# A change to a kernel

A Trainium2 kernel in Tile for eight cores. Each change is traced through the code before it is run; then its result is given, and at the end why.

## The inputs

From the reference program:

~~~python
kernel_name = 'mk_decoder_postln_d1_seqx_r8_7327cc'
~~~

The reference program's inputs, by name, type and shape, before any split over the cores:

~~~text
x: bfloat16 [4, 256, 128]
ctx_1024: bfloat16 [4, 1601, 128]
fside_BxSxS2_0: bfloat16 [4, 256, 1601]
mask_Bx1x1xS2_ff0: bfloat16 [4, 1, 1, 1601]
L0_attn_Wqkv: bfloat16 [384, 128]
L0_attn_Wo: bfloat16 [128, 128]
L0_xattn_Wq: bfloat16 [4, 128, 16, 64]
L0_xattn_Wk: bfloat16 [4, 128, 16, 64]
L0_xattn_Wv: bfloat16 [4, 128, 16, 64]
L0_xattn_Wo: bfloat16 [4, 16, 64, 128]
L0_xattn_Wth: bfloat16 [4, 1, 32]
L0_xattn_bth: bfloat16 [4, 32]
L0_xattn_Wto: bfloat16 [4, 32, 1]
L0_xattn_bto: bfloat16 [4, 1]
L0_xattn_Wf1: bfloat16 [4, 128, 512]
L0_xattn_bf1: bfloat16 [4, 512]
L0_xattn_Wf2: bfloat16 [4, 512, 128]
L0_xattn_bf2: bfloat16 [4, 128]
L0_ffn_Wg: bfloat16 [8, 128]
L0_ffn_W1: bfloat16 [8, 256, 128]
L0_ffn_W2: bfloat16 [8, 128, 256]
L0_ffn_W3: bfloat16 [8, 256, 128]
~~~

## The kernel

This version passes the check below.

~~~python
import math
import numpy as np
import ml_dtypes
import concourse.bass as bass
import concourse.tile as tile
from concourse import mybir
from concourse.kernels.custom_comms.mesh import tile_mesh_allgather_device, tile_mesh_alltoall_device
BF = mybir.dt.bfloat16
F16 = mybir.dt.float16
F32 = mybir.dt.float32
U16 = mybir.dt.uint16
AF = mybir.ActivationFunctionType
ALU = mybir.AluOpType
AX = mybir.AxisListType
EN = mybir.EngineType
GROUPS = [list(range(8))]
L = 4
NT = 13
T2 = 1601
TL = [128] * 12 + [65]
BA = ("core_a", "core_b")
ALL = ("core_a", "core_b", "hbm")
NACT0 = 11
NPOOL0 = 0
NACT = 2
def input_shard_spec():
    return {
        "x": (BA, None, None),
        "ctx_1024": (BA, None, None),
        "fside_BxSxS2_0": (BA, "hbm", None),
        "mask_Bx1x1xS2_ff0": (BA, None, None, None),
        "L0_ffn_Wg": (ALL, None),
        "L0_xattn_Wq": (None, None, ALL, None),
        "L0_xattn_Wk": (None, None, ALL, None),
        "L0_xattn_Wv": (None, None, ALL, None),
        "L0_xattn_Wo": (None, ALL, None, None),
        "L0_ffn_W1": (ALL, None, None),
        "L0_ffn_W2": (ALL, None, None),
        "L0_ffn_W3": (ALL, None, None),
    }
def _tables():
    dh = 8
    pos = np.arange(256, dtype=np.float32)
    freqs = np.exp(-math.log(10000.0) * np.arange(0, dh, 2, dtype=np.float32) / dh)
    ang = np.repeat(pos[:, None] * freqs[None, :], 2, axis=-1)
    rope = np.zeros((2, 128, 2, 128), np.float32)
    for h in range(2):
        a = ang[h * 128:(h + 1) * 128].T
        rope[h, :, 0, :] = np.tile(np.cos(a), (16, 1))
        rope[h, :, 1, :] = np.tile(np.sin(a) * np.where(np.arange(8) % 2 == 0, -1.0, 1.0)[:, None], (16, 1))
    cm = np.zeros((2, 128, 2, 128), np.float32)
    for h in range(2):
        for kt in range(2):
            k = kt * 128 + np.arange(128)[:, None]
            q = h * 128 + np.arange(128)[None, :]
            cm[h, :, kt, :] = (k <= q)
    hm = np.zeros((128, 16), np.float32)
    for h in range(16):
        hm[h * 8:(h + 1) * 8, h] = 1.0
    return rope, cm.astype(ml_dtypes.bfloat16), hm
def kernel(tc, ins, outs):
    nc = tc.nc
    V, S, P, T = nc.vector, nc.scalar, nc.gpsimd, nc.tensor
    rope_np, cm_np, hm_np = _tables()
    rope_d = nc.inline_tensor(rope_np, name="rope_tab")
    cm_d = nc.inline_tensor(cm_np, name="causal_tab")
    hm_d = nc.inline_tensor(hm_np, name="head_tab")
    pid = nc.sync.partition_id()
    hsel = nc.sync.snap(pid % 2)
    with tc.sbuf_pool(name="c", bufs=1) as C, tc.sbuf_pool(name="w2", bufs=2) as W2, \
            tc.sbuf_pool(name="wk", bufs=4) as WK, tc.psum_pool(name="ps", bufs=1) as PS:
        def ct(shape, dt, name, tag=None):
            return C.tile(shape, dt, name=name, tag=tag or name)
        def ps_s(shape=(128, 1024), dt=F32):
            return PS.tile(list(shape), dt, name="ps_s", tag="s", bufs=2)
        def ps_m(shape=(128, 512), dt=F32):
            return PS.tile(list(shape), dt, name="ps_m", tag="m", bufs=1)
        x_d = ins["x"]
        xo_b = ct([128, 128], BF, "xo_b")
        xk_b = ct([128, 2, 128], BF, "xk_b")
        wqkv = ct([128, 5, 128], BF, "wqkv", "mine1")
        wo_n = ct([128, 128], BF, "wo_n")
        rope_k = ct([128, 2, 2, 128], F32, "rope_k")
        rope_q = ct([128, 2, 128], F32, "rope_q")
        cmask = ct([128, 2, 128], BF, "cmask")
        hmask = ct([128, 16], F32, "hmask")
        dist = ct([128, T2], BF, "dist", "g2")
        par = ct([128, 3, 128], BF, "par")
        ctxn = ct([128, NT, 128], BF, "ctxn", "g3")
        maskr = ct([16, 128], BF, "maskr")
        wown = [WK.tile([128, L, 128], BF, name=f"wown{i}", tag="p", bufs=7) for i in range(4)]
        eown = WK.tile([128, 6, 128], BF, name="eown", tag="p", bufs=7)
        nc.sync.dma_start(out=dist[:], in_=ins["fside_BxSxS2_0"][0])
        wq_d = ins["L0_attn_Wqkv"]
        for i, nm in enumerate(("L0_xattn_Wth", "L0_xattn_bth", "L0_xattn_Wto")):
            a = ins[nm]
            a = a[:, :].flatten() if len(a.shape) == 2 else a[:, :, :].flatten()
            nc.scalar.dma_start(out=par[:, i, :], in_=a.partition_broadcast(128))
        nc.sync.dma_start(out=wqkv[:, 0:3], in_=wq_d[:, :].rearrange("(t p) d -> p t d", p=128))
        nc.sync.dma_start(out=wqkv[0:128:2, 3:5], in_=wq_d[1:256:2, :].rearrange("(t p) d -> p t d", p=64))
        nc.sync.dma_start(out=wqkv[1:128:2, 3:5], in_=wq_d[0:256:2, :].rearrange("(t p) d -> p t d", p=64))
        nc.sync.dma_start(out=xk_b[:], in_=x_d[0].rearrange("(t p) d -> p t d", p=128))
        for i, nm in enumerate(("Wq", "Wk", "Wv")):
            nc.scalar.dma_start(out=wown[i][:], in_=ins["L0_xattn_" + nm][:, :, :, :].rearrange("l d n h -> d l (n h)"))
        nc.sync.dma_start(out=xo_b[:], in_=x_d[0, bass.ds(hsel * 128, 128), :])
        nc.sync.dma_start(out=rope_q[:], in_=rope_d[bass.ds(hsel, 1)].rearrange("o p c f -> p (o c) f"))
        nc.sync.dma_start(out=rope_k[:], in_=rope_d[:, :, :, :].rearrange("h p c f -> p h c f"))
        nc.sync.dma_start(out=hmask[:], in_=hm_d[:, :])
        nc.sync.dma_start(out=wown[3][:], in_=ins["L0_xattn_Wo"][:, :, :, :].rearrange("l n h d -> (n h) l d"))
        nc.sync.dma_start(out=cmask[:], in_=cm_d[bass.ds(hsel, 1)].rearrange("o p c f -> p (o c) f"))
        nc.sync.dma_start(out=wo_n[:], in_=ins["L0_attn_Wo"][:, :])
        nc.sync.dma_start(out=ctxn[:, 0:12, :], in_=ins["ctx_1024"][0, 0:1536, :].rearrange("(t p) d -> p t d", p=128))
        nc.sync.dma_start(out=ctxn[0:65, 12, :], in_=ins["ctx_1024"][0, 1536:T2, :])
        mk = ins["mask_Bx1x1xS2_ff0"][0, 0, 0, :]
        nc.sync.dma_start(out=eown[:, 0:2, :], in_=ins["L0_ffn_W1"][0].rearrange("(k p) c -> p k c", p=128))
        nc.sync.dma_start(out=eown[:, 2:4, :], in_=ins["L0_ffn_W3"][0].rearrange("(k p) c -> p k c", p=128))
        nc.sync.dma_start(out=eown[:, 4:6, :], in_=ins["L0_ffn_W2"][0].rearrange("c (k h) -> c k h", k=2))
        wf1_t, wf2_t, bf1_t, bf2_t = [[None] * L for _ in range(4)]
        def load_layer(l):
            wf1_t[l] = W2.tile([128, 512], BF, name=f"wf1{l}", tag="wf1")
            nc.sync.dma_start(out=wf1_t[l][:], in_=ins["L0_xattn_Wf1"][l])
            wf2_t[l] = W2.tile([128, 4, 128], BF, name=f"wf2{l}", tag="wf2")
            nc.sync.dma_start(out=wf2_t[l][:], in_=ins["L0_xattn_Wf2"][l].rearrange("(c p) d -> p c d", p=128))
            bf1_t[l] = W2.tile([1, 512], BF, name=f"bf1{l}", tag="bf1")
            bf2_t[l] = W2.tile([1, 128], BF, name=f"bf2{l}", tag="bf2")
            nc.sync.dma_start(out=bf1_t[l][:], in_=ins["L0_xattn_bf1"][l].unsqueeze(0))
            nc.sync.dma_start(out=bf2_t[l][:], in_=ins["L0_xattn_bf2"][l].unsqueeze(0))
        idb = ct([128, 128], BF, "idb")
        idf = ct([128, 128], F32, "idf")
        for t_ in (idb, idf):
            P.memset(t_[:], 0.0)
            P.affine_select(out=t_[:], in_=t_[:], compare_op=ALU.not_equal, fill=1.0, base=0,
                            pattern=[[-1, 128]], channel_multiplier=1)
        P.memset(maskr[:], -1e30)
        nc.sync.dma_start(out=maskr[0:12, :], in_=mk[0:1536].rearrange("(t p) -> t p", p=128))
        nc.sync.dma_start(out=maskr[12:13, 0:65], in_=mk[1536:T2].unsqueeze(0))
        load_layer(0)
        onesf = ct([128, 128], F32, "onesf")
        V.memset(onesf[:], 1.0)
        onesb = ct([128, 128], BF, "onesb")
        V.memset(onesb[:], 1.0)
        half = ct([128, 2], F32, "half")
        V.memset(half[:, 0:1], 0.5)
        V.memset(half[:, 1:2], -0.5)
        tags = ct([128, 32], U16, "tags")
        for r in range(4):
            for e in range(4):
                V.memset(tags[32 * r:32 * r + 32, 8 * e:8 * e + 8], (4 * (3 - e) + r) * 0x1111)
        D = ct([128, NT, 128], F16, "D")
        V.memset(D[:, 12, :], 0.0)
        ve = ct([128, 2, 16, 9], BF, "ve")
        V.memset(ve[:, :, :, 8:9], 1.0)
        m32 = ct([128, 32], F32, "m32")
        V.tensor_add(m32[:], idf[:, 0:32], idf[:, 32:64])
        V.tensor_add(m32[:], m32[:], idf[:, 64:96])
        V.tensor_add(m32[:], m32[:], idf[:, 96:128])
        w_ = par[:, 0, :]
        b_ = par[:, 1, :]
        o_ = par[:, 2, :]
        absw = ct([128, 128], F32, "absw")
        sB = ct([128, 128], F32, "sB")
        stB = ct([128, 128], F32, "stB")
        nstB = ct([128, 128], F32, "nstB")
        gB = ct([128, 128], F32, "gB")
        G = ct([128, 32], F32, "G")
        def params(a):
            V.tensor_scalar(absw[:, a], w_[:, a], -1.0, None, ALU.mult)
            V.tensor_tensor(absw[:, a], absw[:, a], w_[:, a], ALU.max)
            V.tensor_scalar(absw[:, a], absw[:, a], 1e-30, None, ALU.max)
            V.reciprocal(stB[:, a], absw[:, a])
            V.tensor_scalar(sB[:, a], w_[:, a], 0.0, 2.0, ALU.is_ge, ALU.mult)
            V.scalar_tensor_tensor(stB[:, a], stB[:, a], -1.0, b_[:, a], ALU.mult, ALU.mult)
            V.tensor_scalar(sB[:, a], sB[:, a], -1.0, None, ALU.add)
            V.tensor_scalar(stB[:, a], stB[:, a], 60000.0, -60000.0, ALU.min, ALU.max)
            V.tensor_tensor(gB[:, a], absw[:, a], o_[:, a], ALU.mult)
            V.tensor_scalar(nstB[:, a], stB[:, a], -1.0, None, ALU.mult)
            gv = gB[:, a].rearrange("p (a r) -> p r a", r=4)
            for r in range(4):
                P.tensor_copy(G[32 * r:32 * r + 32, a.start // 4:a.stop // 4], gv[32 * r:32 * r + 32, r, :])
        def hinge_weights(l):
            hw = W2.tile([128, 8, 128], F16, name=f"hw{l}", tag="hw")
            P.tensor_tensor(
                hw[:].rearrange("p a (q c) -> p a q c", c=32),
                m32[:].unsqueeze(1).unsqueeze(1).to_broadcast([128, 8, 4, 32]),
                G[:, 8 * l:8 * l + 8].unsqueeze(2).unsqueeze(3).to_broadcast([128, 8, 4, 32]), ALU.mult)
            return hw
        def stats(src):
            st = WK.tile([128, 6], F32, name="st", tag="st")
            V.bn_stats(st[:], src)
            mv = WK.tile([128, 2], F32, name="mv", tag="mv")
            V.bn_aggr(mv[:], st[:])
            return mv
        def layernorm(dst, src, filler=None):
            mv = stats(src)
            ve_ = WK.tile([128, 1], F32, name="ve_", tag="ve_")
            V.tensor_scalar(ve_[:], mv[:, 1:2], 1e-5, None, ALU.add)
            rs = WK.tile([128, 1], F32, name="rs", tag="rs")
            P.tensor_tensor(rs[:], ve_[:], half[:, 1:2], ALU.pow)
            if filler:
                filler()
            V.tensor_scalar(dst, src, mv[:, 0:1], rs[:], ALU.subtract, ALU.mult)
        def norm(dst, src, filler=None):
            mv = stats(src)
            sd = WK.tile([128, 1], F32, name="sd", tag="sd")
            P.tensor_tensor(sd[:], mv[:, 1:2], half[:, 0:1], ALU.pow)
            if filler:
                filler()
            rs = WK.tile([128, 1], F32, name="rs", tag="rs")
            V.tensor_scalar(rs[:], sd[:], 1e-6, None, ALU.add)
            V.reciprocal(rs[:], rs[:])
            V.tensor_scalar(dst, src, mv[:, 0:1], rs[:], ALU.subtract, ALU.mult)
        H = ct([128, 32, NT * 128], F16, "H")
        Df = D[:].rearrange("p a b -> p (a b)")
        def hinge(l, k, eng):
            c = 32 * l + k
            if eng is S:
                S.activation(H[:, k, :], Df, AF.Relu, bias=nstB[:, c:c + 1], scale=sB[:, c:c + 1])
            else:
                n = 4 if eng is P else 1
                w = NT * 128 // n
                for i in range(n):
                    eng.tensor_scalar(H[:, k, w * i:w * i + w], Df[:, w * i:w * i + w], sB[:, c:c + 1], stB[:, c:c + 1],
                                      ALU.mult, ALU.max)
        def banks(l):
            b = ["a0", "a1", "a2", "m"]
            return b if l % 2 == 0 else b[2:] + b[:2]
        class Bias:
            LO = (0, 512, 1024, 1536)
            def __init__(self, l, order, hw):
                self.l, self.order, self.i = l, order, 0
                self.bank, self.left, self.ready = {}, [8] * 4, []
                self.hw, self.tag = hw, banks(l)
                self.E = W2.tile([128, NT, 128], BF, name=f"E{l}", tag="E", bufs=1)
            def fill(self, n):
                while n > 0 and self.i < len(self.order):
                    c, a = self.order[self.i]
                    self.i += 1
                    n -= 1
                    lo = self.LO[c]
                    w = 512 if c < 3 else 128
                    first = c not in self.bank
                    if first:
                        self.bank[c] = PS.tile([128, 512], F32, name=f"bias{c}", tag=self.tag[c])
                    self.left[c] -= 1
                    T.matmul_sparse(self.bank[c][:, 0:w], self.hw[:, a, :], tags[:], H[:, 4 * a:4 * a + 4, lo:lo + w],
                                    start=first, stop=(self.left[c] == 0))
                    if self.left[c] == 0:
                        self.ready.append(c)
            def exps(self):
                for c in self.ready:
                    lo = self.LO[c]
                    w = 512 if c < 3 else 128
                    S.activation(self.E[:].rearrange("p a b -> p (a b)")[:, lo:lo + w], self.bank[c][:, 0:w], AF.Exp,
                                 bias=negm[:, self.l:self.l + 1])
                self.ready = []
        class NoBias:
            def fill(self, n):
                pass
            def exps(self):
                pass
        x = ct([128, 128], F32, "x")
        def xhatT(src, name, B, n, filler=None, filler2=None):
            xh = WK.tile([128, 128], BF, name=name, tag="xh")
            norm(xh[:], src, filler)
            B.fill(n)
            m = ps_s((128, 128), BF)
            T.transpose(m[:], xh[:], idb[:])
            r = WK.tile([128, 128], BF, name=name + "T", tag="xhT")
            if filler2:
                filler2()
            V.tensor_copy(r[:], m[:])
            return r
        def queries(l, xT_, filler=None):
            qt = ct([128, 16, 128], BF, "qt", "g1")
            pqt = ps_s((128, 8, 128))
            for n in range(8):
                T.matmul(pqt[:, n, :], AM[l][:, n // 2, n % 2, :], xT_[:], start=True, stop=True)
            if filler:
                filler()
            V.tensor_copy(qt[:, 0:4, :], pqt[:, 0:4, :])
            S.copy(qt[:, 4:8, :], pqt[:, 4:8, :])
            def fin(j):
                pq2 = PS.tile([128, 4, 128], F32, name="pq2", tag=banks(l)[3])
                for i in range(4):
                    n = 8 + 4 * j + i
                    T.matmul(pq2[:, i, :], AM[l][:, n // 2, n % 2, :], xT_[:], start=True, stop=True)
                V.tensor_copy(qt[:, 8 + 4 * j:12 + 4 * j, :], pq2[:])
            return qt, fin
        def evac(acc, ob, act):
            for i in range(3):
                n = 3 if i < 2 else 2
                rd = WK.tile([128, 3], F32, name="rd", tag="rd")
                V.reciprocal(rd[:, 0:n], acc[i][:, 0:n, 128])
                if i == 1 and act:
                    for j in range(3):
                        S.mul(ob[:, 3 + j, :], acc[i][:, j, 0:128], rd[:, j:j + 1])
                else:
                    V.tensor_tensor(ob[:, 3 * i:3 * i + n, :], acc[i][:, 0:n, 0:128],
                                    rd[:, 0:n].unsqueeze(2).to_broadcast([128, n, 128]), ALU.mult)
        def project(l, hf, oT, py):
            for h in range(8):
                n = 8 * hf + h
                T.matmul(py, oT[:, h, :], AM[l][:, n // 2, 2 + n % 2, :], start=(h == 0), stop=(h == 7))
        def attention(l, qt, fin, E):
            ps, acc = {}, {}
            X = banks(l)
            def front(u):
                hf, t = divmod(u, NT)
                tl = TL[t]
                s = ps_s()
                for j in range(2):
                    T.matmul(s[0:tl, 512 * j:512 * j + 512], ctxT[:, 128 * t:128 * t + tl],
                             qt[:, 8 * hf + 4 * j:8 * hf + 4 * j + 4, :], start=True, stop=True)
                p = WK.tile([128, 8, 128], BF, name="p", tag="p", bufs=7)
                S.activation(p[0:tl].rearrange("p a b -> p (a b)"), s[0:tl, :], AF.Exp)
                ps[u] = p
            def mult(u):
                hf, t = divmod(u, NT)
                tl = TL[t]
                eng = P if (u % 2 == 1 and u < 24) else V
                eng.tensor_tensor(ps[u][0:tl], ps[u][0:tl], E[0:tl, t, :].unsqueeze(1).to_broadcast([tl, 8, 128]), ALU.mult)
            def back(u):
                hf, t = divmod(u, NT)
                tl = TL[t]
                if t == 0:
                    acc[hf] = [PS.tile([128, 3, 129], F32, name=f"acc{i}", tag=X[(i + 3 * hf) % 4]) for i in range(3)]
                for h in range(8):
                    T.matmul(acc[hf][h // 3][:, h % 3, :], ps[u][0:tl, h, :], ctxe[0:tl, t, :],
                             start=(t == 0 and h % 3 == 0), stop=(t == NT - 1), skip_group_check=True)
                del ps[u]
            more = l + 1 < L
            hw = None
            todo = list(range(26)) if more else []
            def hv_(n):
                for _ in range(n):
                    if todo:
                        hinge(l + 1, todo.pop(0), V)
            hv_(2)
            for u in range(2 * NT):
                front(u)
                if u != 16:
                    mult(u)
                if 4 <= u <= 16:
                    back(u - 4)
                elif u >= 18:
                    back(u - 5)
                if u == 16:
                    ob = WK.tile([128, 8, 128], BF, name="ob", tag="ob", bufs=1)
                    evac(acc[0], ob, False)
                    mult(u)
                if u in (3, 6):
                    fin(u // 3 - 1)
                if u == 19:
                    m = PS.tile([128, 8, 128], BF, name="ep", tag=X[2])
                    for h in range(8):
                        T.transpose(m[:, h, :], ob[:, h, :], idb[:])
                    oT = WK.tile([128, 8, 128], BF, name="oT", tag="oT", bufs=1)
                    V.tensor_copy(oT[:, 0:4, :], m[:, 0:4, :])
                    S.copy(oT[:, 4:8, :], m[:, 4:8, :])
                if u == 21:
                    py = PS.tile([128, 128], F32, name="ey", tag=X[2])
                    project(l, 0, oT, py[:])
                    V.tensor_tensor(x[:], x[:], py[:], ALU.add)
                if more and u == 24:
                    hw = hinge_weights(l + 1)
                hv_(0 if u in (0, 3, 15, 16, 17) else (2 if u in (5, 9, 13) else 1))
            hv_(32)
            if more:
                hinge(l + 1, 30, S)
            for u in range(21, 26):
                back(u)
            return acc[1], hw
        todo = {S: list(range(NACT0)), P: [], V: list(range(NACT0 + NPOOL0, 32))}
        for k in range(NACT0, NACT0 + NPOOL0):
            todo[P] += [(k, i) for i in range(8)]
        def hv_(n):
            for _ in range(min(n, len(todo[V]))):
                hinge(0, todo[V].pop(0), V)
        def ha_(n):
            for _ in range(min(n, len(todo[S]))):
                hinge(0, todo[S].pop(0), S)
        def hp_(n):
            for _ in range(min(n, len(todo[P]))):
                k, i = todo[P].pop(0)
                w = NT * 128 // 8
                P.tensor_scalar(H[:, k, w * i:w * i + w], Df[:, w * i:w * i + w], sB[:, k:k + 1], stB[:, k:k + 1],
                                ALU.mult, ALU.max)
        MS = tc.manual_schedule(engines={EN.PE, EN.DVE, EN.Activation, EN.Pool})
        MS.__enter__()
        rmx = ct([128, 800], BF, "rmx", "g5")
        rmn = ct([128, 800], BF, "rmn")
        for (r_, op) in ((rmx, ALU.max), (rmn, ALU.min)):
            V.tensor_tensor(r_[:], dist[:, 0:800], dist[:, 800:1600], op)
        params(slice(0, 32))
        pd = ps_s((128, 16, 128), BF)
        for t in range(NT):
            T.transpose(pd[0:TL[t], t, :], dist[:, 128 * t:128 * t + TL[t]], idb[:])
        V.tensor_copy(D[:, 0:7, :], pd[:, 0:7, :])
        S.copy(D[:, 7:12, :], pd[:, 7:12, :])
        S.copy(D[0:65, 12, :], pd[0:65, 12, :])
        hw0 = hinge_weights(0)
        wqT = ct([128, 5, 128], BF, "wqT")
        xT = ct([128, 3, 128], BF, "xT")
        pt = ps_s((128, 16, 128), BF)
        for i in range(5):
            T.transpose(pt[:, i, :], wqkv[:, i, :], idb[:])
        T.transpose(pt[:, 6, :], xk_b[:, 0, :], idb[:])
        T.transpose(pt[:, 7, :], xk_b[:, 1, :], idb[:])
        S.copy(wqT[:], pt[:, 0:5, :])
        S.copy(xT[:, 1:3, :], pt[:, 6:8, :])
        pt2 = PS.tile([128, 128], BF, name="pt2", tag="a2")
        T.transpose(pt2[:], xo_b[:], idb[:])
        S.copy(xT[:, 0, :], pt2[:])
        pq = PS.tile([128, 4, 128], F32, name="pq", tag="a0")
        pk = PS.tile([128, 2, 256], F32, name="pk", tag="a1")
        xkT = xT[:, 1:3, :].rearrange("p a b -> p (a b)")
        T.matmul(pk[:, 0, :], wqT[:, 1, :], xkT, start=True, stop=True)
        T.matmul(pk[:, 1, :], wqT[:, 4, :], xkT, start=True, stop=True)
        T.matmul(pq[:, 0, :], wqT[:, 0, :], xT[:, 0, :], start=True, stop=True)
        T.matmul(pq[:, 1, :], wqT[:, 3, :], xT[:, 0, :], start=True, stop=True)
        T.matmul(pq[:, 2, :], xT[:, 1, :], wqT[:, 2, :], start=True, stop=True)
        T.matmul(pq[:, 3, :], xT[:, 2, :], wqT[:, 2, :], start=True, stop=True)
        hv_(1)
        hp_(4)
        for (r_, op) in ((rmx, ALU.max), (rmn, ALU.min)):
            V.tensor_tensor(r_[:, 0:400], r_[:, 0:400], r_[:, 400:800], op)
            V.tensor_tensor(r_[:, 0:200], r_[:, 0:200], r_[:, 200:400], op)
            V.tensor_tensor(r_[:, 0:1], r_[:, 0:1], dist[:, 1600:1601], op)
        rg = ct([128, 2], F32, "rg")
        V.tensor_reduce(rg[:, 0:1], rmx[:, 0:200], AX.X, ALU.max)
        V.tensor_reduce(rg[:, 1:2], rmn[:, 0:200], AX.X, ALU.min, negate=True)
        ka = ct([128, 2, 2, 128], F32, "ka", "g5")
        V.tensor_tensor(ka[:], pk[:].rearrange("p c (h f) -> p c h f", h=2),
                        rope_k[:].rearrange("p h c f -> p c h f"), ALU.mult)
        qa = ct([128, 2, 128], F32, "qa")
        V.tensor_tensor(qa[:], pq[:, 0:2, :], rope_q[:], ALU.mult)
        kT = ct([128, 2, 128], BF, "kT")
        V.tensor_tensor(kT[:], ka[:, 0], ka[:, 1], ALU.add)
        qT = ct([128, 128], BF, "qT")
        V.tensor_tensor(qT[:], qa[:, 0, :], qa[:, 1, :], ALU.add)
        S.copy(ve[:, :, :, 0:8], pq[:, 2:4, :].rearrange("p t (h c) -> p t h c", c=8))
        pw = ps_s((128, 16, 128), BF)
        for l in range(L):
            for i in range(3):
                T.transpose(pw[:, 3 * l + i, :], wown[i][:, l, :], idb[:])
        wTs = [WK.tile([128, 6, 128], BF, name=f"wT{i}", tag="p", bufs=7) for i in range(2)]
        S.copy(wTs[0][:], pw[:, 0:6, :])
        def fold(l, dst, ps):
            wT, l3 = wTs[l // 2], 3 * (l % 2)
            for j in range(2):
                a = slice(64 * j, 64 * j + 64)
                T.matmul(ps[:, 4 * j, :], wT[a, l3, :], wT[a, l3 + 1, :], start=True, stop=True)
                T.matmul(ps[:, 4 * j + 1, :], wT[a, l3 + 2, :], wown[3][a, l, :], start=True, stop=True)
        AM = {0: W2.tile([128, 8, 4, 128], BF, name="AM0", tag="AM")}
        mine0 = ct([128, 4, 128], BF, "mine0")
        pf = ps_s((128, 8, 128))
        fold(0, mine0, pf)
        S.mul(mine0[:, 0:2, :], pf[:, 0:5:4, :], 0.125)
        S.copy(mine0[:, 2:4, :], pf[:, 1:6:4, :])
        tile_mesh_allgather_device(tc, AM[0][:].rearrange("p r j d -> p r (j d)"), mine0[:].rearrange("p j d -> p (j d)"),
                                   "R p c -> S p R c", replica_groups=GROUPS)
        S.copy(wTs[1][:], pw[:, 6:12, :])
        qm = ct([128, 16, 128], BF, "qm", "g1")
        for h in range(8):
            V.tensor_scalar(qm[:, h, :], qT[:], hmask[:, h:h + 1], None, ALU.mult)
        hp_(2)
        po = PS.tile([128, 16, 9], F32, name="po", tag="m")
        un, sp = [(0, 0), (1, 0), (0, 1), (1, 1)], {}
        def sfront(i):
            kt, hf = un[i]
            s = ps_s()
            for j in range(2):
                T.matmul(s[:, 512 * j:512 * j + 512], kT[:, kt, :],
                         qm[:, 8 * hf + 4 * j:8 * hf + 4 * j + 4, :], start=True, stop=True)
            p = WK.tile([128, 8, 128], BF, name="p", tag="p", bufs=7)
            S.activation(p[:].rearrange("p a b -> p (a b)"), s[:], AF.Exp, scale=1.0 / math.sqrt(8.0))
            sp[i] = p
        def sback(i):
            kt, hf = un[i]
            p = sp.pop(i)
            V.tensor_tensor(p[:], p[:], cmask[:, kt, :].unsqueeze(1).to_broadcast([128, 8, 128]), ALU.mult)
            for h in range(8):
                hh = 8 * hf + h
                T.matmul(po[:, hh, :], p[:, h, :], ve[:, kt, hh, :],
                         start=(i == 0 and h == 0), stop=(kt == 1), skip_group_check=True)
        sfront(0)
        sfront(1)
        for h in range(8, 16):
            V.tensor_scalar(qm[:, h, :], qT[:], hmask[:, h:h + 1], None, ALU.mult)
        params(slice(32, 128))
        s4 = ct([128, 32], F32, "s4")
        st4 = ct([128, 32], F32, "st4")
        g4 = ct([128, 32], F32, "g4")
        for l in range(L):
            a = slice(32 * l, 32 * l + 32)
            P.tensor_copy(s4[a, :], sB[a, a])
            P.tensor_copy(st4[a, :], stB[a, a])
            P.tensor_copy(g4[a, :], gB[a, a])
        sfront(2)
        sback(0)
        hv_(1)
        sfront(3)
        sback(1)
        hv_(1)
        sback(2)
        hv_(1)
        sback(3)
        ha_(2)
        pt3 = PS.tile([128, 128], BF, name="pt3", tag="a2")
        T.transpose(pt3[:], wo_n[:], idb[:])
        woT = ct([128, 128], BF, "woT")
        V.tensor_copy(woT[:], pt3[:])
        hp_(5)
        mrow = ct([16, 1], F32, "mrow")
        V.tensor_reduce(mrow[:], maskr[:], AX.X, ALU.max)
        pm1 = ps_s((1, 16))
        T.transpose(pm1[:], mrow[:], idf[0:16, 0:16])
        mm1 = ct([1, 1], F32, "mm1")
        hv_(1)
        V.tensor_reduce(mm1[:], pm1[:], AX.X, ALU.max, negate=True)
        pm2 = ps_s((128, 1))
        T.matmul(pm2[:], onesf[0:1, :], mm1[:], start=True, stop=True)
        nmx = ct([128, 1], F32, "nmx")
        hv_(1)
        V.tensor_copy(nmx[:], pm2[:])
        pm3 = ps_s((128, 16), BF)
        T.transpose(pm3[:], maskr[:], idb[0:16, 0:16])
        wmask = ct([128, 16], F32, "wmask")
        S.activation(wmask[:], pm3[:], AF.Exp, bias=nmx[:])
        rsa = ct([128, 16], F32, "rsa")
        V.reciprocal(rsa[:], po[:, :, 8])
        oa = ct([128, 128], BF, "oa")
        V.tensor_tensor(oa[:].rearrange("p (h c) -> p h c", c=8), po[:, :, 0:8],
                        rsa[:].unsqueeze(2).to_broadcast([128, 16, 8]), ALU.mult)
        ptm = ps_s((128, 128), BF)
        T.transpose(ptm[:], oa[:], idb[:])
        oaT = ct([128, 128], BF, "oaT")
        hv_(1)
        V.tensor_copy(oaT[:], ptm[:])
        py = ps_s((128, 128))
        T.matmul(py[:], oaT[:], woT[:], start=True, stop=True)
        x1 = ct([128, 128], F32, "x1")
        xr = ct([128, 128], F32, "xr")
        ha_(1)
        hv_(1)
        V.tensor_tensor(xr[:], py[:], xo_b[:], ALU.add)
        layernorm(x1[:], xr[:], lambda: hv_(1))
        ctxT = ct([128, NT * 128], BF, "ctxT")
        pc = ps_s((128, 16, 128), BF)
        for t in range(NT):
            T.transpose(pc[:, t, 0:TL[t]], ctxn[0:TL[t], t, :], idb[0:TL[t], 0:TL[t]])
        S.copy(ctxT[:, 0:1024], pc[:, 0:8, :].rearrange("p a b -> p (a b)"))
        S.copy(ctxT[:, 1024:T2], pc[:].rearrange("p a b -> p (a b)")[:, 1024:T2])
        ha_(2)
        qt, fin = queries(0, xhatT(x1[:], "xa", NoBias(), 0, lambda: hv_(1), lambda: hv_(1)), lambda: hv_(2))
        ctxe = ct([128, NT, 129], BF, "ctxe")
        V.tensor_copy(ctxe[:, :, 128], wmask[:, 0:NT])
        for t in range(NT):
            (V if t < 6 else P).tensor_scalar(ctxe[0:TL[t], t, 0:128], ctxn[0:TL[t], t, :], wmask[0:TL[t], t:t + 1], None, ALU.mult)
        V.tensor_copy(x[:], x1[:])
        ha_(32)
        B = Bias(0, [(c, a) for a in (3, 4, 5, 6, 7, 2, 0, 1) for c in (0, 1, 2, 3)], hw0)
        B.fill(12)
        gs = ct([128, 128], F32, "gs")
        V.tensor_tensor(gs[:], gB[:], stB[:], ALU.mult)
        pr = ps_s((2, 128))
        T.transpose(pr[:], rg[:], idf[:])
        r1 = ct([2, 1], F32, "r1")
        V.tensor_reduce(r1[:], pr[:], AX.X, ALU.max)
        corr = ct([128, 4], F32, "corr")
        V.tensor_reduce(corr[:, 0:1], gs[:, 0:NACT0], AX.X, ALU.add)
        r2 = ct([2, 2], F32, "r2")
        V.tensor_scalar(r2[:], idf[0:2, 0:2], r1[:], None, ALU.mult)
        V.tensor_reduce(corr[:, 1:4], gs[:].rearrange("p (l k) -> p l k", k=32)[:, 1:4, 32 - NACT:32], AX.X, ALU.add)
        pr2 = ps_s((128, 2))
        T.matmul(pr2[:], onesf[0:2, :], r2[:], start=True, stop=True)
        kn = ct([128, 32], F32, "kn")
        V.tensor_tensor(kn[:], s4[:], st4[:], ALU.mult)
        V.tensor_tensor(kn[:], kn[:], m32[:], ALU.mult)
        hv_(1)
        cand = ct([128, 3], F32, "cand")
        V.tensor_reduce(cand[:, 0:1], kn[:], AX.X, ALU.add)
        V.tensor_copy(cand[:, 1:2], pr2[:, 0:1])
        V.tensor_scalar(cand[:, 2:3], pr2[:, 1:2], -1.0, None, ALU.mult)
        hv_(1)
        V.tensor_scalar(cand[:, 0:1], cand[:, 0:1], cand[:, 1:2], cand[:, 2:3], ALU.min, ALU.max)
        fc = ct([128, 3, 32], F32, "fc")
        for i in (1, 2, 0):
            V.scalar_tensor_tensor(fc[:, i, :], s4[:], cand[:, i:i + 1], st4[:], ALU.mult, ALU.max)
        hv_(1)
        V.tensor_tensor(fc[:], fc[:], g4[:].unsqueeze(1).to_broadcast([128, 3, 32]), ALU.mult)
        f3 = ct([128, 3], F32, "f3")
        V.tensor_reduce(f3[:], fc[:], AX.X, ALU.add)
        f1 = ct([128, 1], F32, "f1")
        V.tensor_reduce(f1[:], f3[:], AX.X, ALU.max)
        pr3 = ps_s((1, 128))
        T.transpose(pr3[:], f1[:], idf[:])
        hv_(1)
        m1 = ct([1, 4], F32, "m1")
        V.tensor_reduce(m1[:], pr3[:].rearrange("p (l k) -> p l k", l=4), AX.X, ALU.max, negate=True)
        pr4 = ps_s((128, 4))
        T.matmul(pr4[:], onesf[0:1, :], m1[:], start=True, stop=True)
        negm = ct([128, 4], F32, "negm")
        hv_(32)
        V.tensor_tensor(negm[:], pr4[:], corr[:], ALU.add)
        mine1 = ct([128, 18, 128], BF, "mine1", "mine1")
        for (l, o) in ((1, 0), (2, 0), (3, 0)):
            pf = ps_s((128, 8, 128))
            fold(l, None, pf)
            S.mul(mine1[:, 4 * l - 4:4 * l - 2, :], pf[:, 0:5:4, :], 0.125)
            S.copy(mine1[:, 4 * l - 2:4 * l, :], pf[:, 1:6:4, :])
        pe = ps_s((128, 16, 128), BF)
        for i in range(6):
            T.transpose(pe[:, i, :], eown[:, i, :], idb[:])
        S.copy(mine1[:, 12:18, :], pe[:, 0:6, :])
        min_d = nc.dram_tensor("own_weights", [128, 18 * 128], BF)
        all_d = nc.dram_tensor("all_weights", [8, 128, 18 * 128], BF)
        nc.sync.dma_start(out=min_d[:, :], in_=mine1[:].rearrange("p a b -> p (a b)"))
        tile_mesh_allgather_device(tc, all_d[:, :, :], min_d[:, :], replica_groups=GROUPS, stream="w")
        def load_am(l):
            AM[l] = W2.tile([128, 8, 4, 128], BF, name=f"AM{l}", tag="AM")
            nc.sync.dma_start(out=AM[l][:].rearrange("p r j d -> p r (j d)"),
                              in_=all_d[:, :, 512 * l - 512:512 * l].rearrange("r p c -> p r c"))
        ha_(32)
        hv_(32)
        hp_(32)
        B.fill(12)
        B.fill(32)
        B.exps()
        load_am(1)
        order = [(c, a) for c in (0, 1, 2) for a in range(6)] + [(c, a) for c in (0, 1, 2) for a in (6, 7)] + [(3, a) for a in range(8)]
        if True:
            for l in range(L):
                if l + 1 < L:
                    load_layer(l + 1)
                if l in (1, 2):
                    load_am(l + 1)
                more = l + 1 < L
                acc, hw = attention(l, qt, fin, B.E)
                B = Bias(l + 1, order, hw) if more else NoBias()
                ob = WK.tile([128, 8, 128], BF, name="ob", tag="ob", bufs=1)
                B.fill(4)
                evac(acc, ob, True)
                m = ps_s((128, 8, 128), BF)
                for h in range(8):
                    T.transpose(m[:, h, :], ob[:, h, :], idb[:])
                oT = WK.tile([128, 8, 128], BF, name="oT", tag="oT", bufs=1)
                V.tensor_copy(oT[:, 0:4, :], m[:, 0:4, :])
                S.copy(oT[:, 4:8, :], m[:, 4:8, :])
                if more:
                    hinge(l + 1, 31, S)
                    hinge(l + 1, 26, V)
                    hinge(l + 1, 27, V)
                B.fill(3)
                py = ps_s((128, 128))
                project(l, 1, oT, py[:])
                V.tensor_tensor(x[:], x[:], py[:], ALU.add)
                ph = ps_s((128, 4, 128))
                for c in range(4):
                    T.matmul(ph[:, c, :], bf1_t[l][:, 128 * c:128 * c + 128], onesb[0:1, :], start=(c == 0), stop=False,
                             skip_group_check=True)
                xT_ = xhatT(x[:], "xf", B, 8, (lambda: hinge(l + 1, 28, V)) if more else None)
                if more:
                    hinge(l + 1, 29, V)
                B.fill(1)
                for c in range(4):
                    T.matmul(ph[:, c, :], wf1_t[l][:, 128 * c:128 * c + 128], xT_[:], start=False, stop=True, skip_group_check=True)
                hs = WK.tile([128, 4, 128], BF, name="hs", tag="hs", bufs=1)
                V.tensor_scalar(hs[:, 0:2, :], ph[:, 0:2, :], 0.0, None, ALU.max)
                S.activation(hs[:, 2:4, :], ph[:, 2:4, :], AF.Relu)
                B.exps()
                B.fill(1)
                py = ps_s((128, 128))
                T.matmul(py[:], onesb[0:1, :], bf2_t[l][:], start=True, stop=False)
                for c in range(4):
                    T.matmul(py[:], hs[:, c, :], wf2_t[l][:, c, :], start=False, stop=(c == 3))
                V.tensor_tensor(x[:], x[:], py[:], ALU.add)
                if l + 1 < L:
                    xT_ = xhatT(x[:], "xa", B, 8)
                    qt, fin = queries(l + 1, xT_)
                    B.fill(32)
                    B.exps()
        MS.__exit__(None, None, None)
        xn = ct([128, 128], F32, "xn")
        norm(xn[:], x[:])
        V.tensor_tensor(xn[:], xn[:], x1[:], ALU.add)
        x2 = ct([128, 128], F32, "x2")
        layernorm(x2[:], xn[:])
        Hf = H[:].rearrange("p a b -> p (a b)").bitcast(BF)
        def hv(i, inner):
            return Hf[:, 2048 * i:2048 * i + 2048].rearrange("p (a b) -> p a b", b=inner)
        wg = ct([128, 1], BF, "wg")
        nc.sync.dma_start(out=wg[:], in_=ins["L0_ffn_Wg"][0, :].unsqueeze(1))
        w1T, w3T, w2T = hv(3, 128), hv(4, 128), hv(5, 128)
        for i, w_ in enumerate((w1T, w3T, w2T)):
            nc.sync.dma_start(out=w_.rearrange("p (r k) c -> p r (k c)", k=2),
                              in_=all_d[:, :, 1536 + 256 * i:1792 + 256 * i].rearrange("r p c -> p r c"))
        hl = ct([128, 2, 128], BF, "hl")
        V.tensor_copy(hl[:, 0, :], x2[:])
        V.tensor_tensor(hl[:, 1, :], x2[:], hl[:, 0, :], ALU.subtract)
        m = ps_m((128, 2, 128), BF)
        T.transpose(m[:, 0, :], hl[:, 0, :], idb[:])
        T.transpose(m[:, 1, :], hl[:, 1, :], idb[:])
        x2T = ct([128, 256], BF, "x2T")
        V.tensor_copy(x2T[:], m[:].rearrange("p a b -> p (a b)"))
        xall = ct([128, 8, 256], BF, "xall", "g3")
        tile_mesh_allgather_device(tc, xall[:], x2T[:], "R p c -> S p R c", replica_groups=GROUPS)
        wgB = ct([128, 128], BF, "wgB")
        V.tensor_copy(wgB[:], wg[:].to_broadcast([128, 128]))
        ohalf = ct([128, 1], BF, "ohalf")
        V.memset(ohalf[:], 0.5)
        sb = ps_s()
        for c in range(2):
            for i in range(2):
                T.matmul(sb[:, 512 * c:512 * c + 512], wgB[:], xall[:, 4 * c:4 * c + 4, 128 * i:128 * i + 128],
                         start=(i == 0), stop=(i == 1))
        pcx = ps_s((128, 8))
        for r in range(8):
            for i in range(2):
                T.matmul(pcx[:, r:r + 1], xall[:, r, 128 * i:128 * i + 128], wg[:],
                         start=(r == 0 and i == 0), stop=(i == 1), skip_group_check=True)
        sc = ct([128, 8], F32, "sc")
        V.tensor_copy(sc[:], pcx[:])
        sbc = Hf[:, 40960:43008].bitcast(F32)
        S.copy(sbc, sb[:])
        NA = 4
        pcnt = PS.tile([128, 8], F32, name="pcnt", tag="m")
        gm = ct([128, 1], F32, "gm")
        for r in (7, 0, 6, 1, 5, 2, 4, 3):
            g_ = Hf[:, 32768 + 1024 * r:33792 + 1024 * r]
            if r < 8 - NA:
                V.tensor_scalar(g_, sbc, sc[:, r:r + 1], None, ALU.is_lt)
            else:
                S.activation(g_, sb[:], AF.Sign, bias=sc[:, r:r + 1], scale=-1.0)
        V.tensor_reduce(gm[:], sbc, AX.X, ALU.max, negate=True)
        first = True
        for r in (7, 0, 6, 1, 5, 2, 4, 3):
            g_ = Hf[:, 32768 + 1024 * r:33792 + 1024 * r]
            for b in range(8):
                T.matmul(pcnt[:, b:b + 1], g_[:, 128 * b:128 * b + 128], onesb[:, 0:1] if r < 8 - NA else ohalf[:],
                         start=first, stop=(r == 3), skip_group_check=True)
                first = False
        ew = ct([128, 8], F32, "ew")
        S.activation(ew[:], sc[:], AF.Exp, bias=gm[:])
        es = ct([128, 1], F32, "es")
        V.scalar_tensor_tensor(ew[:], pcnt[:], 127.75 - 64.0 * NA, ew[:], ALU.is_lt, ALU.mult, accum_out=es[:])
        pes = ps_s((128, 1))
        T.matmul(pes[:], onesf[:], es[:], start=True, stop=True)
        rs = ct([128, 1], F32, "rsw")
        V.reciprocal(rs[:], pes[:])
        V.tensor_scalar(ew[:], ew[:], rs[:], 0.5, ALU.mult, ALU.mult)
        wt = ct([128, 8, 1], F32, "wt")
        tile_mesh_alltoall_device(tc, wt[:], ew[:].unsqueeze(2), replica_groups=GROUPS)
        vs = []
        for g in range(4):
            h1 = PS.tile([128, 4, 128], F32, name="h1", tag=("a0", "a2")[g % 2])
            h3 = PS.tile([128, 4, 128], F32, name="h3", tag=("a1", "m")[g % 2] if g < 2 else "a1")
            for c in range(4):
                T.matmul(h1[:, c, :], w1T[:, 4 * g + c, :], x2T[:, 0:128], start=True, stop=True)
            for c in range(4):
                T.matmul(h3[:, c, :], w3T[:, 4 * g + c, :], x2T[:, 0:128], start=True, stop=True)
            th = Hf[:, 16384 + 4096 * g:16384 + 4096 * g + 1024].bitcast(F32).rearrange("p (a b) -> p a b", b=128)
            S.activation(th, h1[:], AF.Tanh, scale=0.5)
            u = Hf[:, 17408 + 4096 * g:17408 + 4096 * g + 1024].bitcast(F32).rearrange("p (a b) -> p a b", b=128)
            V.scalar_tensor_tensor(u, th, 1.0, h1[:], ALU.add, ALU.mult)
            v = Hf[:, 18432 + 4096 * g:18432 + 4096 * g + 512].rearrange("p (a b) -> p a b", b=128)
            V.tensor_tensor(v, u, h3[:], ALU.mult)
            vs.append(v)
        ye = ps_s((128, 8, 128))
        yb = Hf[:, 43008:44032].rearrange("p (a b) -> p a b", b=128)
        for g in range(4):
            for e in range(2):
                for c in range(2):
                    ee = 2 * g + e
                    T.matmul(ye[:, ee, :], vs[g][:, 2 * e + c, :], w2T[:, 2 * ee + c, :],
                             start=(c == 0 and ee % 4 == 0), stop=(c == 1), skip_group_check=True)
            if g % 2 == 1:
                S.copy(yb[:, 2 * g - 2:2 * g + 2, :], ye[:, 2 * g - 2:2 * g + 2, :])
        wd = Hf[:, 44032:45056].rearrange("p (a b) -> p a b", b=128)
        px = ps_s((128, 128))
        for e in range(8):
            if e % 3 == 2:
                S.mul(wd[:, e, :], idb[:], wt[:, e, :])
            else:
                V.tensor_scalar(wd[:, e, :], idb[:], wt[:, e, :], None, ALU.mult)
            T.matmul(px[:], wd[:, e, :], yb[:, e, :], start=(e == 0), stop=(e == 7))
        xf = ct([128, 128], F32, "xf")
        V.tensor_tensor(xf[:], x2[:], px[:], ALU.add)
        ob_ = ct([128, 128], BF, "ob_")
        layernorm(ob_[:], xf[:])
        oall = ct([128, 8, 128], BF, "oall", "g1")
        tile_mesh_allgather_device(tc, oall[:], ob_[:], "R p c -> S p R c", replica_groups=GROUPS)
        nc.sync.dma_start(out=outs[0][:, :, :].rearrange("b (h p) d -> p (b h) d", p=128), in_=oall[:])
~~~

## The check

Each version is built for the chip and then run in the instruction-level simulator with its race detector on. The run must end, and the outputs must be finite and agree with the reference within bounds. A version can fail by a data race, a semaphore race, a deadlock, NaN or inf, wrong values, a read of memory that it has not written, or a refusal by the build. The simulator fills memory that was never written with NaN and refuses most reads of bytes that still belong to an earlier tile. Tile gives a tile its slot at its first write; tiles of one tag take their slots in the order in which the code first writes them, while other ready work may be reordered; a deadlock over slots is found when the kernel is built. The race detector takes semaphore waits and drains, with what follows from them, as order. Queue order serves between TensorE's matmuls and transposes, except in the row-tile case below; on another engine it does not order a compute instruction's write after an earlier compute instruction's read, whatever the distance. It also counts as data races, when nothing orders them, two engines on one PSUM bank and 32-partition quadrant, reads included; two matmuls from different row tiles of one tiling mode into one bank and quadrant; and two Pool instructions in which different Q7 cores both read or both write the same 16 partitions, the cores being counted from each operand's start partition. A wait on an engine's compute instruction covers its earlier compute instructions. Most reads of SBUF or PSUM bytes last written under another tensor's name are refused, padding included.

## Change 1, to the kernel above

~~~diff
--- before.py
+++ after.py
@@ -20,7 +20,7 @@
 TL = [128] * 12 + [65]
 BA = ("core_a", "core_b")
 ALL = ("core_a", "core_b", "hbm")
-NACT0 = 11
+NACT0 = 10
 NPOOL0 = 0
 NACT = 2
 def input_shard_spec():
@@ -558,13 +558,13 @@
         for t in range(NT):
             (V if t < 6 else P).tensor_scalar(ctxe[0:TL[t], t, 0:128], ctxn[0:TL[t], t, :], wmask[0:TL[t], t:t + 1], None, ALU.mult)
         V.tensor_copy(x[:], x1[:])
-        ha_(32)
-        B = Bias(0, [(c, a) for a in (3, 4, 5, 6, 7, 2, 0, 1) for c in (0, 1, 2, 3)], hw0)
+        ha_(5)
+        pr = ps_s((2, 128))
+        T.transpose(pr[:], rg[:], idf[:])
+        B = Bias(0, [(c, a) for a in (3, 4, 5, 0, 6, 1, 2, 7) for c in (0, 1, 2, 3)], hw0)
         B.fill(12)
         gs = ct([128, 128], F32, "gs")
         V.tensor_tensor(gs[:], gB[:], stB[:], ALU.mult)
-        pr = ps_s((2, 128))
-        T.transpose(pr[:], rg[:], idf[:])
         r1 = ct([2, 1], F32, "r1")
         V.tensor_reduce(r1[:], pr[:], AX.X, ALU.max)
         corr = ct([128, 4], F32, "corr")
@@ -601,8 +601,8 @@
         pr4 = ps_s((128, 4))
         T.matmul(pr4[:], onesf[0:1, :], m1[:], start=True, stop=True)
         negm = ct([128, 4], F32, "negm")
+        B.fill(8)
         hv_(32)
-        V.tensor_tensor(negm[:], pr4[:], corr[:], ALU.add)
         mine1 = ct([128, 18, 128], BF, "mine1", "mine1")
         for (l, o) in ((1, 0), (2, 0), (3, 0)):
             pf = ps_s((128, 8, 128))
@@ -617,14 +617,12 @@
         all_d = nc.dram_tensor("all_weights", [8, 128, 18 * 128], BF)
         nc.sync.dma_start(out=min_d[:, :], in_=mine1[:].rearrange("p a b -> p (a b)"))
         tile_mesh_allgather_device(tc, all_d[:, :, :], min_d[:, :], replica_groups=GROUPS, stream="w")
+        ha_(32)
+        V.tensor_tensor(negm[:], pr4[:], corr[:], ALU.add)
         def load_am(l):
             AM[l] = W2.tile([128, 8, 4, 128], BF, name=f"AM{l}", tag="AM")
             nc.sync.dma_start(out=AM[l][:].rearrange("p r j d -> p r (j d)"),
                               in_=all_d[:, :, 512 * l - 512:512 * l].rearrange("r p c -> p r c"))
-        ha_(32)
-        hv_(32)
-        hp_(32)
-        B.fill(12)
         B.fill(32)
         B.exps()
         load_am(1)
~~~

### Trace

1. The hunks, in order.
   - `NACT0 = 11` becomes 10. This changes the split of layer 0's hinge rows in `H` and the slice `gs[:, 0:NACT0]`.
   - `ha_(32)` becomes `ha_(5)`. `pr` (PSUM tag "s") and its transpose move above `B.fill(12)`. The order of `a` becomes 3,4,5,0,6,1,2,7.
   - `B.fill(8)` is added before `hv_(32)`, and the `negm` add leaves that place.
   - After the weights gather, `ha_(32)` and the `negm` add appear. `hv_(32)`, `hp_(32)` and `B.fill(12)` are removed there.

2. Work lists: `todo[S]` is `range(10)`, so rows 0..9. `todo[V]` is `range(10, 32)`, so rows 10..31. `todo[P]` is empty because `NPOOL0 = 0`, so losing `hp_(32)` drops no instruction.

3. Is every ScalarE row emitted? The earlier calls are `ha_(2)`, `ha_(1)` and `ha_(2)`, giving rows 0..4. `ha_(5)` then gives rows 5..9, and the list is empty. The later `ha_(32)` emits nothing. Groups a=0 and a=1 (rows 0..7) are complete on the ScalarE side before the fills.

4. Does the correction follow the split? ScalarE computes relu(s·D − st), which is max(s·D, st) − st, and so needs g·st added back for rows 0..9. The slice `gs[:, 0:NACT0]` covers 0..9. Row 10 goes to VectorE in max form and needs none. The numbers agree.

5. Which VectorE rows exist at `B.fill(12)`? The `hv_` calls before it are:
   - after the `pq` matmuls: 1 (row 10);
   - after `sback(0)`, `sback(1)`, `sback(2)`: 4 in total (rows 11, 12, 13);
   - before the `mm1` reduce, before the `nmx` copy, before the `oaT` copy: 7 in total (14, 15, 16);
   - before `xr`: 8 (17);
   - the `layernorm` filler: 9 (18);
   - `xhatT`'s filler and filler2: 11 (19, 20);
   - the `queries` filler `hv_(2)`: 13 (21, 22).
   
   The `ctxe` lines and the `x` copy hold no `hv_`. Thirteen pops from a list that starts at 10 end at row 22. With the old start of 11 they ended at row 23.

6. What does `B.fill(12)` read? The order is built with c innermost, so twelve entries are a=3, 4, 5 over c=0..3. The read is `H[:, 4 * a:4 * a + 4, lo:lo + w]`. First trip: a=3, rows 12..15, written. Middle: a=4, rows 16..19, written. Last: a=5, rows 20..23. Rows 20, 21 and 22 are written; row 23 is not.

7. Could something else have written row 23? `H` is `ct([128, 32, NT * 128], F16, "H")` with its own tag, and no memset touches it. Its only writers here are `hinge` calls. `hinge(0, 23, V)` is emitted by the next `hv_(1)`, after the `kn` products, later in the program than the matmuls. Dependencies come from program order, so that later write becomes a write after the read and cannot supply the read. The section also runs under `manual_schedule`. All four a=5 matmuls take never-written bytes.

8. The second fill, `B.fill(8)`, takes a=0 and a=6. By then four more `hv_(1)` have run (after `kn`, before the `cand` min/max, before the `fc` multiply, after the `pr3` transpose), giving rows 23..26. Group a=6 needs rows 24..27, and row 27 comes only from `hv_(32)` below. This is the same shortfall of one row. Groups 1, 2 and 7 are filled by `B.fill(32)` after `hv_(32)`, so they are complete.

9. Does holding `pr4` longer block tag "s" (2 slots)? The first `pf` takes `pr3`'s slot and the second needs whichever of the two slots is free; that of `pr4` is free only after the `negm` add. That add is on VectorE behind `hv_(32)` and needs `pr4` and `corr`, neither of which depends on `pf`. No VectorE instruction between them waits for a fold. There is a wait but no cycle.

10. Does the early `pr` suffer? `rg` was written long before, and `pr` is read by the `r1` reduce. The next "s" tile, `pr2`, takes the slot of `pt`-style earlier tiles already read. `negm` is written before `B.exps()` reads it. This closes.

11. Weighing: the shortfall of steps 5 to 7 is certain on every schedule and is met first, at the a=5 matmuls; row 27 follows from the same cause. The bytes read are NaN fill, so NaN would spread into the bias, but the primary fault is the read of unwritten `H[:, 23]`. The forecast is a failure by an uninitialised read.

Verdict before the run: it reads memory that it has not written, or goes out of bounds (chance of passing: 3 in 100).

### Result

The version read memory that it had not written, or went out of bounds.

~~~text
concourse.bass_interp.WorkerFailure: Worker process crashed during simulation: 1 (exit code 1), 2 (exit code 1), 3 (exit code 1), 4 (exit code 1), 5 (exit code 1), 6 (exit code 1), 7 (exit code 1), 8 (exit code 1)
Worker 1 raised RuntimeError: Attempt to read data for sbuf tensor H_207 (id: 42) accessed memory that's partially uninitialized
(The other workers' errors are in this exception's `raised`, and on stderr.)
~~~

## Trying a fix

Steps 5 to 8 found it: the message's partially uninitialized `H_207` is the tile `H`, whose row 23 `B.fill(12)` reads unwritten, with row 27 short at `B.fill(8)`. One more VectorE row before the first fill supplies both and keeps `NACT0 = 10`.

~~~diff
--- before.py
+++ after.py
@@ -560,4 +560,5 @@
         V.tensor_copy(x[:], x1[:])
         ha_(5)
+        hv_(1)
         pr = ps_s((2, 128))
         T.transpose(pr[:], rg[:], idf[:])
~~~

Fourteen pops now write rows 10 to 23 before `B.fill(12)`, and four more reach row 27 before `B.fill(8)`; `hv_(32)` writes 28 to 31. The correction still covers rows 0 to 9. The added hinge needs only `D`, `sB` and `stB`, so it brings no space or slot. The risk left is `pr4` holding its slot across the folds until the late `negm` add; that add waits for no fold, so no cycle is expected. Chance of passing: 88 in 100.

The patched version passed the check.

The pass confirms that row 23 ahead of `B.fill(12)`, with row 27 following from it, was enough, and that the late `negm` add makes no deadlock over slots; the patched version was not run on a chip. The patch cures the fault. It gives up no part of the change, but puts one hinge row ahead of the `gs` product on VectorE. A `B.fill(8)` in place of `B.fill(12)` is another place to mend.

## Why change 1 failed

A partial fill may take a group only when all four of its `H` rows have been written earlier in the program, since a write emitted later cannot supply an earlier read. The rule comes from the message and the code. Before the change, `NACT0 = 11` made the same pops end on the last row of a=5.

A chip would be harmed too: by the code, the matmul takes whatever bytes lie in the unwritten row, and the row's real values never enter the bias.

The trace in hindsight. The forecast was right, by the right cause. Steps 5 to 7 decided it.

Step 10 is loose in "takes the slot of `pt`-style earlier tiles": with two "s" slots in the order `m`, `pqt`, `pr`, `pr2`, the slot is that of `pqt`, read by the copies in `queries`.

Step 8's second shortfall stands in the failing code but was not run past the first refusal. The patched version lacks it, because the added pop moves every later row up by one. Its pass in the simulator also bears out step 9: holding `pr4` across the folds makes no deadlock.

To carry over. When the start of a work list, the number of pops or the order of a fill is changed, recount the rows that each engine has written before each partial fill and check that they include every row which that fill's groups read.
